# A change to a kernel

A Trainium2 kernel in raw Bass. Each change is traced through the code before it is run; then its result is given, and at the end why.

## The inputs

From the reference program:

~~~python
kernel_name = 'mk_adj_resnorm_d1_adj_r2_10e70f'
_drawn_inputs = setup_inputs
def setup_inputs(seed: int=0):
    np.random.seed(seed)
    _w = jnp.asarray
    def _rec_inputs():
        import jax
        import jax.numpy as jnp
        _gk = jax.random.key(seed)
        x = 7.22e-05 + 1 * jax.random.normal(jax.random.fold_in(_gk, 1), (64, 128, 256), jnp.float32)
        _a = jax.random.bernoulli(jax.random.fold_in(_gk, 2), 0.125, (128, 128))
        _a = jnp.logical_or(_a, jnp.swapaxes(_a, -1, -2))
        _a = jnp.logical_or(_a, jnp.eye(128, dtype=bool))
        _af = _a.astype(jnp.float32)
        _af = _af * jax.random.uniform(jax.random.fold_in(_gk, 3), (128, 128), jnp.float32, 0.05, 0.00390622)
        adj = _af
        return (x, adj)
    x, adj = _rec_inputs()
    def _L0_gnn_setup():
        import jax, jax.numpy as jnp
        import numpy as np
        B, N, D, T = (64, 128, 256, 3)
        def _lin(v, W, b):
            return jnp.einsum('...i,oi->...o', v, W) + b
        key = jax.random.key(seed)
        ks = jax.random.split(key, 12)
        s2 = 1.0 / np.sqrt(2 * D)
        s1 = 1.0 / np.sqrt(D)
        return {'x': jax.random.normal(ks[0], (B, N, D), jnp.float32), 'in_mat': jax.random.uniform(ks[1], (N, N), jnp.float32) / N, 'out_mat': jax.random.uniform(ks[2], (N, N), jnp.float32) / N, 'w3_w': jax.random.normal(ks[3], (D, 2 * D), jnp.float32) * s2, 'w3_b': jnp.zeros((D,), jnp.float32), 'u3_w': jax.random.normal(ks[4], (D, D), jnp.float32) * s1, 'u3_b': jnp.zeros((D,), jnp.float32), 'w4_w': jax.random.normal(ks[5], (D, 2 * D), jnp.float32) * s2, 'w4_b': jnp.zeros((D,), jnp.float32), 'w5_w': jax.random.normal(ks[6], (D, 2 * D), jnp.float32) * s2, 'w5_b': jnp.zeros((D,), jnp.float32), 'u5_w': jax.random.normal(ks[7], (D, D), jnp.float32) * s1, 'u5_b': jnp.zeros((D,), jnp.float32)}
    _L0_gnn_all = _L0_gnn_setup()
    _L0_gnn_in = {k: v for k, v in _L0_gnn_all.items() if k in ('w3_w', 'w3_b', 'u3_w', 'u3_b', 'w4_w', 'w4_b', 'w5_w', 'w5_b', 'u5_w', 'u5_b')}
    del _L0_gnn_all
    return {'x': x, 'adj': adj, 'L0_gnn_w3_w': _L0_gnn_in['w3_w'], 'L0_gnn_w3_b': _L0_gnn_in['w3_b'], 'L0_gnn_u3_w': _L0_gnn_in['u3_w'], 'L0_gnn_u3_b': _L0_gnn_in['u3_b'], 'L0_gnn_w4_w': _L0_gnn_in['w4_w'], 'L0_gnn_w4_b': _L0_gnn_in['w4_b'], 'L0_gnn_w5_w': _L0_gnn_in['w5_w'], 'L0_gnn_w5_b': _L0_gnn_in['w5_b'], 'L0_gnn_u5_w': _L0_gnn_in['u5_w'], 'L0_gnn_u5_b': _L0_gnn_in['u5_b']}
def setup_inputs(seed=0):
    import zlib
    import numpy as np
    out = dict(_drawn_inputs(seed))
    spreads = {'L0_gnn_w3_b': (0.0, 0.442),
     'L0_gnn_u3_b': (0.0, 0.387),
     'L0_gnn_w4_b': (0.0, 0.8),
     'L0_gnn_w5_b': (0.0, 0.1),
     'L0_gnn_u5_b': (0.0, 0.1)}
    factors = {'L0_gnn_w4_w': 3.296}
    for name, (base, spread) in spreads.items():
        noise = np.random.default_rng([zlib.crc32(name.encode()), seed]).standard_normal(out[name].shape)
        drawn = base * np.exp(spread * noise) if base else spread * noise
        out[name] = jnp.asarray(drawn.astype(out[name].dtype))
    for name, factor in factors.items():
        out[name] = (out[name] * factor).astype(out[name].dtype)
    return out
~~~

## The kernel

This version passes the check below.

~~~python
from contextlib import ExitStack
import concourse.bass as bass
from concourse import mybir
F32 = mybir.dt.float32
F32R = mybir.dt.float32r
ALU = mybir.AluOpType
ACT = mybir.ActivationFunctionType
STEPS = 3
SLOTS = 4
P = 128
EPS = 1e-5
def build(nc, x_rows, x_cols, adj_t, w3_t, w4_t, w5_t, u3_t, u5_t, biases, out_rows):
    N, B, D = x_rows.shape
    ROWS = 512
    GB = ROWS // N
    C = D // P
    HB = GB // 2
    HALF = ROWS // 2
    FR = STEPS * SLOTS
    ROUNDS = B // (GB * SLOTS)
    BLK = 32
    QUADS = P // BLK
    NBLK = ROWS // BLK
    DMA = 16
    assert N == P and C == 2 and GB == 4 and ROUNDS * GB * SLOTS == B
    ctx = ExitStack()
    with ctx:
        def sb(name, shape, dt=F32):
            return ctx.enter_context(nc.sbuf_tensor(name, shape, dt))
        def ps(name):
            return ctx.enter_context(nc.psum_tensor(name, [P, 2, ROWS], F32))
        def sem(name):
            return ctx.enter_context(nc.semaphore(name))
        ident = sb("ident", [P, P])
        neg_half = sb("neg_half", [P, GB])
        wide = [sb(f"wide{k}", [P, 2, C, D]) for k in range(3)]
        square = [sb(f"square{k}", [P, C, D]) for k in range(2)]
        wsum = [sb(f"wsum{k}", [P, C, D]) for k in range(3)]
        table_probe = sb("table_probe", [P, GB])
        bias_in = sb("bias_in", [P, 5, C])
        bias = sb("bias", [P, 3, C])
        wt_hi = [sb(f"wt_hi{k}", [P, C, D], F32R) for k in range(5)]
        wt_lo = [sb(f"wt_lo{k}", [P, C, D], F32R) for k in range(5)]
        adjT = sb("adjT", [P, N])
        W3, W4, W5, U3, U5 = range(5)
        BZ, BR, BV = range(3)
        xT = [sb(f"xT{q}", [P, C, ROWS]) for q in range(SLOTS)]
        hT = [sb(f"hT{q}", [P, C, ROWS]) for q in range(SLOTS)]
        hn = [sb(f"hn{q}", [P, C, GB, P]) for q in range(SLOTS)]
        stats = [sb(f"stats{q}", [P, GB, 6]) for q in range(SLOTS)]
        meanvar = [sb(f"meanvar{q}", [P, GB, 2]) for q in range(SLOTS)]
        var_eps = [sb(f"var_eps{q}", [P, GB]) for q in range(SLOTS)]
        neg_mean = [sb(f"neg_mean{q}", [P, GB]) for q in range(SLOTS)]
        rstd = [sb(f"rstd{q}", [P, GB]) for q in range(SLOTS)]
        shift = [sb(f"shift{q}", [P, GB]) for q in range(SLOTS)]
        x_in = [sb(f"x_in{k}", [P, GB, D]) for k in range(2)]
        hb = [sb(f"hb{k}", [P, C, GB, QUADS, BLK]) for k in range(2)]
        z = [sb(f"z{k}", [P, C, ROWS]) for k in range(2)]
        y = [sb(f"y{k}", [P, GB, D]) for k in range(2)]
        hT_hi = sb("hT_hi", [P, C, ROWS], F32R)
        hT_lo = sb("hT_lo", [P, C, ROWS], F32R)
        aT_hi = sb("aT_hi", [P, C, ROWS], F32R)
        aT_lo = sb("aT_lo", [P, C, ROWS], F32R)
        r_sb = sb("r_sb", [P, C, ROWS])
        rh = sb("rh", [P, C, ROWS])
        rh_hi = sb("rh_hi", [P, C, ROWS], F32R)
        rh_lo = sb("rh_lo", [P, C, ROWS], F32R)
        dz = sb("dz", [P, C, ROWS])
        ps_v, ps_a = ps("ps_v"), ps("ps_a")
        ps_g = [ps(f"ps_g{k}") for k in range(2)]
        def f32(t):
            return t.bitcast(F32)
        def half(t, h):
            return t[:, :, h * HALF:(h + 1) * HALF]
        def by_chunk(bank):
            return bank.rearrange("p (c r) -> p c r", c=C)
        def by_batch(bank):
            return bank.rearrange("p (b d) -> p b d", b=HB)
        w_loaded = [sem(f"w_loaded{k}") for k in range(5)]
        adjT_loaded, bias_loaded = sem("adjT_loaded"), sem("bias_loaded")
        ident_zero, ident_ready, neg_half_ready = sem("ident_zero"), sem("ident_ready"), sem("neg_half_ready")
        wsum_ready, bias_ready = sem("wsum_ready"), sem("bias_ready")
        wt_hi_ready, wt_lo_ready = sem("wt_hi_ready"), sem("wt_lo_ready")
        x_loaded = [sem(f"x_loaded{k}") for k in range(2)]
        stored = [sem(f"stored{k}") for k in range(2)]
        xT_loaded = [sem(f"xT_loaded{q}") for q in range(SLOTS)]
        xh_ready = [sem(f"xh_ready{q}") for q in range(SLOTS)]
        moved = [sem(f"moved{q}") for q in range(SLOTS)]
        stats_ready = [sem(f"stats_ready{q}") for q in range(SLOTS)]
        meanvar_ready = [sem(f"meanvar_ready{q}") for q in range(SLOTS)]
        var_eps_ready = [sem(f"var_eps_ready{q}") for q in range(SLOTS)]
        neg_mean_ready = [sem(f"neg_mean_ready{q}") for q in range(SLOTS)]
        rstd_ready = [sem(f"rstd_ready{q}") for q in range(SLOTS)]
        shift_ready = [sem(f"shift_ready{q}") for q in range(SLOTS)]
        normed = [sem(f"normed{q}") for q in range(SLOTS)]
        hb_ready = sem("hb_ready")
        y_transposed = sem("y_transposed")
        hT_hi_ready = sem("hT_hi_ready")
        hT_lo_ready = sem("hT_lo_ready")
        a_ready = sem("a_ready")
        a_hi_ready = sem("a_hi_ready")
        a_lo_ready = sem("a_lo_ready")
        rpre_ready = sem("rpre_ready")
        r_ready = sem("r_ready")
        zpre_ready = sem("zpre_ready")
        z_ready = sem("z_ready")
        rh_ready = sem("rh_ready")
        rh_hi_ready = sem("rh_hi_ready")
        rh_lo_ready = sem("rh_lo_ready")
        vpre_ready = sem("vpre_ready")
        v_ready = sem("v_ready")
        d_ready = sem("d_ready")
        zd_ready = sem("zd_ready")
        h_ready = sem("h_ready")
        pool_passed, dve_passed = sem("pool_passed"), sem("dve_passed")
        def frames(i, j):
            return FR * i + (j + 1)
        def moves(i, j):
            return QUADS ** 2 * DMA * (STEPS * i + j // SLOTS + 1)
        def turn(i, q):
            return SLOTS // 2 * i + (q // 2 + 1)
        def xT_loads(i, q):
            return DMA * (i + (C if q == 0 else 1))
        def frame_before(i, j):
            return (i, j - 1) if j > 0 else (i - 1, FR - 1)
        def two_before(i, j):
            return (i, j - 2) if j >= 2 else (i - 1, j - 2 + FR)
        def h_of(j):
            return xT[j] if j < SLOTS else hT[j % SLOTS]
        PREPARED = (U3, W4, W5, W3, U5)
        SUMMED = {W4: 1, W5: 2, W3: 4}
        def weight(k):
            return square[k - U3] if k in (U3, U5) else wsum[k]
        block = ctx.enter_context(nc.Block())
        @block.sync
        def _(sp):
            def load_cols(i, q, c=slice(0, C)):
                sp.dma_start(xT[q][:, c, :], x_cols[:, bass.ds(SLOTS * i + q, 1), c, :].rearrange("p g c r -> p (g c) r")).then_inc(xT_loaded[q], DMA)
            def load_rows(i, q):
                sp.dma_start(x_in[q % 2][:, :, :],
                             x_rows[:, bass.ds((SLOTS * i + q) * GB, GB), :]).then_inc(x_loaded[q % 2], DMA)
            def load(i, q):
                oi, oq = (i, q - 2) if q >= 2 else (i - 1, q + 2)
                sp.wait_ge(a_ready, 2 * frames(oi, oq))
                load_rows(i, q)
            def move(i, j):
                sp.wait_ge(hb_ready, frames(i, j))
                for n in range(QUADS):
                    for f in range(QUADS):
                        sp.dma_start(hn[j % SLOTS][n * BLK:(n + 1) * BLK, :, :, f * BLK:(f + 1) * BLK],
                                     hb[j % 2][f * BLK:(f + 1) * BLK, :, :, n, :]).then_inc(moved[j % SLOTS], DMA)
            def store(i, q):
                sp.wait_ge(normed[q], GB * (i + 1))
                sp.dma_start(out_rows[:, bass.ds((SLOTS * i + q) * GB, GB), :],
                             y[q % 2][:, :, :]).then_inc(stored[q % 2], DMA)
            def frame(i, j, carry, refill):
                if j < 2:
                    load(i, j + 2)
                if carry and j < SLOTS:
                    store(i - 1, j)
                if carry or j > 0:
                    bi, bj = frame_before(i, j)
                    move(bi, bj)
                    if refill and bj >= FR - SLOTS:
                        load_cols(bi + 1, bj % SLOTS)
            for k in range(2):
                sp.sem_inc(stored[k], DMA)
            wide_in = [w3_t, w4_t, w5_t]
            def load_wide(k):
                sp.dma_start(wide[k][:, :, :, :], wide_in[k]).then_inc(w_loaded[k], DMA)
            sp.dma_start(adjT[:, :], adj_t).then_inc(adjT_loaded, DMA)
            load_rows(0, 0)
            for c in range(C):
                load_cols(0, 0, slice(c, c + 1))
            load_wide(W4)
            load_wide(W5)
            load_wide(W3)
            load_rows(0, 1)
            load_cols(0, 1)
            sp.dma_start(square[1][:, :, :], u5_t).then_inc(w_loaded[U5], DMA)
            load_cols(0, 2)
            load_cols(0, 3)
            EARLY = SLOTS
            for j in range(EARLY):
                frame(0, j, False, False)
            with sp.Fori(1, ROUNDS) as i:
                load(i, 0)
                load(i, 1)
                for j in range(EARLY, FR):
                    frame(i - 1, j, True, True)
                for j in range(EARLY):
                    frame(i, j, True, True)
            last = ROUNDS - 1
            for j in range(EARLY, FR - 1):
                frame(last, j, True, False)
            for q in range(SLOTS - 1):
                store(last, q)
            for hf in range(2):
                part = slice(hf * HB, (hf + 1) * HB)
                sp.wait_ge(normed[SLOTS - 1], GB * last + HB * (hf + 1))
                sp.dma_start(out_rows[:, B - GB + hf * HB:B - GB + (hf + 1) * HB, :],
                             y[1][:, part, :]).then_inc(stored[1], DMA)
            sp.wait_ge(stored[0], DMA * (SLOTS // 2 * ROUNDS + 1))
            sp.wait_ge(stored[1], DMA * (SLOTS // 2 * ROUNDS + 2))
        @block.tensor
        def _(pe):
            def product(dst, lhs_hi, lhs_lo, rhs_hi, rhs_lo, first, last):
                nc.tensor.matmul(dst, lhs_lo, rhs_hi, start=first, stop=False, skip_group_check=True)
                nc.tensor.matmul(dst, lhs_hi, rhs_lo, start=False, stop=False, skip_group_check=True)
                return nc.tensor.matmul(dst, lhs_hi, rhs_hi, start=False, stop=last, skip_group_check=True)
            def dense(dst, k, oc, hi, lo, start, stop):
                for kc in range(C):
                    cols = slice(oc * P, (oc + 1) * P)
                    done = product(dst[:, oc, :], wt_hi[k][:, kc, cols], wt_lo[k][:, kc, cols],
                                   hi[:, kc, :], lo[:, kc, :], start and kc == 0, stop and kc == C - 1)
                return done
            def aggregate(i, j):
                q = j % SLOTS
                if j < SLOTS:
                    pe.wait_ge(x_loaded[q % 2], DMA * turn(i, q))
                else:
                    pe.wait_ge(moved[q], moves(i, j - SLOTS))
                for hf in range(2):
                    bank = by_chunk(ps_a[:, hf, :])
                    for bb in range(HB):
                        b = hf * HB + bb
                        for c in range(C):
                            h_nodes = x_in[q % 2][:, b, c * P:(c + 1) * P] if j < SLOTS else hn[q][:, c, b, :]
                            done = nc.tensor.matmul(bank[:, c, bb * N:(bb + 1) * N], h_nodes,
                                                    adjT[:, :], start=True, stop=True)
                    done.then_inc(a_ready, 1)
            def u_product(i, j):
                pe.wait_ge(hT_hi_ready, C * frames(i, j))
                pe.wait_ge(hT_lo_ready, C * frames(i, j))
                for oc in range(C):
                    dense(ps_g[j % 2], U3, oc, hT_hi, hT_lo, True, False)
            def first_half(i, j, carry):
                aggregate(i, j)
                if carry or j >= 2:
                    pe.wait_ge(z_ready, C * frames(*two_before(i, j)))
                u_product(i, j)
            def gate_r(i, j):
                pe.wait_ge(a_hi_ready, 2 * frames(i, j))
                pe.wait_ge(a_lo_ready, 2 * frames(i, j))
                for oc in range(C):
                    dense(ps_g[j % 2], W4, oc, aT_hi, aT_lo, False, True).then_inc(rpre_ready, 1)
            def gate_z(i, j):
                for oc in range(C):
                    pe.wait_ge(r_ready, C * frames(i, j) - 1 + oc)
                    dense(ps_g[j % 2], W3, oc, aT_hi, aT_lo, False, True).then_inc(zpre_ready, 1)
            def value(i, j, carry):
                for oc in range(C):
                    if carry or j > 0:
                        pe.wait_ge(d_ready, C * frames(*frame_before(i, j)) - 1 + oc)
                    dense(ps_v, W5, oc, aT_hi, aT_lo, True, False)
            def second_half(i, j, carry):
                gate_r(i, j)
                value(i, j, carry)
                gate_z(i, j)
            def candidate(i, j):
                pe.wait_ge(rh_hi_ready, C * frames(i, j))
                pe.wait_ge(rh_lo_ready, C * frames(i, j))
                for oc in range(C):
                    dense(ps_v, U5, oc, rh_hi, rh_lo, False, True).then_inc(vpre_ready, 1)
            def weight_ready(k):
                pe.wait_ge(wt_hi_ready, PREPARED.index(k) + 1)
                pe.wait_ge(wt_lo_ready, PREPARED.index(k) + 1)
            def keep_warm(n):
                for _ in range(n):
                    nc.tensor.transpose(ps_g[0][:, 0, 0:P], ident[:, :], ident[:, :])
            def first_round():
                pe.wait_ge(ident_ready, 1)
                keep_warm(24)
                pe.wait_ge(adjT_loaded, DMA)
                aggregate(0, 0)
                keep_warm(8)
                weight_ready(U3)
                u_product(0, 0)
                weight_ready(W4)
                gate_r(0, 0)
                weight_ready(W5)
                value(0, 0, False)
                weight_ready(W3)
                gate_z(0, 0)
                first_half(0, 1, False)
                weight_ready(U5)
                candidate(0, 0)
                for j in range(1, FR):
                    second_half(0, j, False)
                    if j < FR - 1:
                        first_half(0, j + 1, False)
                        candidate(0, j)
            first_round()
            with nc.Fori(1, ROUNDS, engines=(pe.engine,), hint_back_edge=True) as i:
                first_half(i, 0, True)
                candidate(i - 1, FR - 1)
                for j in range(FR):
                    second_half(i, j, True)
                    if j < FR - 1:
                        first_half(i, j + 1, True)
                        candidate(i, j)
            def output(q, c, dst):
                for b in range(GB):
                    done = nc.tensor.transpose(by_batch(dst[:, b // HB, :])[:, b % HB, c * P:(c + 1) * P],
                                               hT[q][:, c, b * N:(b + 1) * N], ident[:, :])
                    if c == C - 1 and b % HB == HB - 1:
                        done.then_inc(y_transposed, 1)
            last = ROUNDS - 1
            pe.wait_ge(a_lo_ready, 2 * frames(last, FR - 1))
            for c in range(C):
                pe.wait_ge(h_ready, C * frames(last, FR - 2) - 1 + c)
                output(SLOTS - 2, c, ps_a)
            candidate(last, FR - 1)
            pe.wait_ge(z_ready, C * frames(last, FR - 2))
            for c in range(C):
                pe.wait_ge(h_ready, C * frames(last, FR - 1) - 1 + c)
                output(SLOTS - 1, c, ps_g[0])
        @block.scalar
        def _(act):
            def split_first_half(i, j):
                for hf in range(2):
                    a_high(i, j, hf)
            def a_high(i, j, hf):
                act.wait_ge(a_ready, 2 * frames(i, j) - 1 + hf)
                nc.scalar.copy(half(aT_hi, hf), by_chunk(ps_a[:, hf, :])).then_inc(a_hi_ready, 1)
            def h_high(i, j, c):
                if j < SLOTS:
                    act.wait_ge(xT_loaded[j], xT_loads(i, j))
                else:
                    act.wait_ge(h_ready, C * frames(i, j - SLOTS) - 1 + c)
                nc.scalar.copy(hT_hi[:, c, :], h_of(j)[:, c, :]).then_inc(hT_hi_ready, 1)
            def tanh_v(i, j):
                for oc in range(C):
                    act.wait_ge(vpre_ready, C * frames(i, j) - 1 + oc)
                    nc.scalar.activation(ps_v[:, oc, :], ps_v[:, oc, :], ACT.Tanh,
                                         bias=bias[:, BV, oc:oc + 1]).then_inc(v_ready, 1)
            def normalise(i, q):
                act.wait_ge(shift_ready[q], i + 1)
                act.wait_ge(stored[q % 2], DMA * turn(i, q))
                for b in range(GB):
                    nc.scalar.activation(y[q % 2][:, b, :].rearrange("p (c f) -> p c f", c=C),
                                         hn[q][:, :, b, :], ACT.Identity, bias=shift[q][:, b:b + 1],
                                         scale=rstd[q][:, b:b + 1]).then_inc(normed[q], 1)
            def frame(i, j, carry, following, first=False):
                if carry or j > 0:
                    tanh_v(*frame_before(i, j))
                if j == FR - 1:
                    normalise(i, 0)
                elif carry and j < SLOTS - 1:
                    normalise(i - 1, j + 1)
                for oc in range(C):
                    if following and not first:
                        h_high(*following, oc)
                    act.wait_ge(rpre_ready, C * frames(i, j) - 1 + oc)
                    nc.scalar.activation(r_sb[:, oc, :], ps_g[j % 2][:, oc, :], ACT.Sigmoid,
                                         bias=bias[:, BR, oc:oc + 1]).then_inc(r_ready, 1)
                    if first and oc == 0:
                        weight_high(W3)
                for oc in range(C):
                    act.wait_ge(rh_ready, C * frames(i, j) - 1 + oc)
                    nc.scalar.copy(rh_hi[:, oc, :], rh[:, oc, :]).then_inc(rh_hi_ready, 1)
                for oc in range(C):
                    act.wait_ge(zpre_ready, C * frames(i, j) - 1 + oc)
                    if (carry or j >= 2) and oc == 0:
                        act.wait_ge(zd_ready, C * frames(i, j - 2))
                    nc.scalar.activation(z[j % 2][:, oc, :], ps_g[j % 2][:, oc, :], ACT.Sigmoid,
                                         bias=bias[:, BZ, oc:oc + 1]).then_inc(z_ready, 1)
                if first:
                    for oc in range(C):
                        h_high(*following, oc)
                    weight_high(U5)
                if following:
                    split_first_half(*following)
            def weight_high(k):
                if k in SUMMED:
                    act.wait_ge(wsum_ready, SUMMED[k])
                else:
                    act.wait_ge(w_loaded[k], DMA)
                nc.scalar.copy(wt_hi[k][:, :, :], weight(k)[:, :, :]).then_inc(wt_hi_ready, 1)
            act.dma_start(square[0][:, :, :], u3_t).then_inc(w_loaded[U3], DMA)
            act.dma_start(bias_in[:, :, :], biases).then_inc(bias_loaded, DMA)
            act.wait_ge(neg_half_ready, 1)
            nc.scalar.activation(table_probe[:, :], neg_half[:, :], ACT.Sigmoid)
            weight_high(U3)
            h_high(0, 0, 0)
            h_high(0, 0, 1)
            for hf in range(2):
                a_high(0, 0, hf)
            weight_high(W4)
            weight_high(W5)
            act.wait_ge(bias_ready, 3)
            frame(0, 0, False, (0, 1), first=True)
            for j in range(1, FR - 1):
                frame(0, j, False, (0, j + 1))
            with act.Fori(1, ROUNDS) as i:
                frame(i - 1, FR - 1, False, (i, 0))
                for j in range(FR - 1):
                    frame(i, j, True, (i, j + 1))
            last = ROUNDS - 1
            frame(last, FR - 1, False, None)
            tanh_v(last, FR - 1)
            normalise(last, 1)
            q = SLOTS - 2
            act.wait_ge(shift_ready[q], ROUNDS)
            act.wait_ge(stored[0], DMA * turn(last, q))
            for b in range(GB):
                nc.scalar.activation(y[0][:, b, :], by_batch(ps_a[:, b // HB, :])[:, b % HB, :], ACT.Identity,
                                     bias=shift[q][:, b:b + 1], scale=rstd[q][:, b:b + 1]).then_inc(normed[q], 1)
            q = SLOTS - 1
            act.wait_ge(stored[1], DMA * turn(last, q))
            for hf in range(2):
                act.wait_ge(shift_ready[q], last + 1 + hf)
                for b in range(hf * HB, (hf + 1) * HB):
                    nc.scalar.activation(y[1][:, b, :], by_batch(ps_g[0][:, hf, :])[:, b % HB, :], ACT.Identity,
                                         bias=shift[q][:, b:b + 1], scale=rstd[q][:, b:b + 1]).then_inc(normed[q], 1)
        @block.vector
        def _(dve):
            def statistics(i, q):
                dve.wait_ge(moved[q], moves(i, FR - SLOTS + q))
                for b in range(GB):
                    nc.vector.bn_stats(stats[q][:, b, :], hn[q][:, :, b, :]).then_inc(stats_ready[q], 1)
                dve.wait_ge(stats_ready[q], GB * (i + 1))
                dve.sem_inc(dve_passed, 1)
                for b in range(GB):
                    nc.vector.bn_aggr(meanvar[q][:, b, :], stats[q][:, b, :]).then_inc(meanvar_ready[q], 1)
            def transpose_blocks(i, j, again):
                dve.wait_ge(h_ready, C * frames(i, j))
                if again:
                    bi, bj = (i, j - 2) if j >= 2 else (i - 1, j - 2 + FR)
                    dve.wait_ge(moved[bj % SLOTS], moves(bi, bj))
                nc.vector.transpose(hb[j % 2][:, :, :, :, :].rearrange("p c b n f -> p (c b n f)"),
                                    hT[j % SLOTS][:, :, :].rearrange("p c r -> p (c r)")).then_inc(hb_ready, 1)
            def a_low(i, j, hf):
                dve.wait_ge(a_hi_ready, 2 * frames(i, j) - 1 + hf)
                nc.vector.tensor_tensor(half(aT_lo, hf), by_chunk(ps_a[:, hf, :]), f32(half(aT_hi, hf)),
                                        ALU.subtract).then_inc(a_lo_ready, 1)
            def v_minus_h(i, j, c):
                dve.wait_ge(v_ready, C * frames(i, j) - 1 + c)
                nc.vector.tensor_tensor(dz[:, c, :], ps_v[:, c, :], h_of(j)[:, c, :],
                                        ALU.subtract).then_inc(d_ready, 1)
            def times_z(i, j, c):
                dve.wait_ge(d_ready, C * frames(i, j) - 1 + c)
                nc.vector.tensor_tensor(dz[:, c, :], dz[:, c, :], z[j % 2][:, c, :],
                                        ALU.mult).then_inc(zd_ready, 1)
            def new_h(i, j, c):
                dve.wait_ge(zd_ready, C * frames(i, j) - 1 + c)
                base = h_of(j)
                if j >= FR - SLOTS:
                    base = xT[j % SLOTS]
                    dve.wait_ge(xh_ready[j % SLOTS], i + 1)
                nc.vector.tensor_tensor(hT[j % SLOTS][:, c, :], dz[:, c, :], base[:, c, :],
                                        ALU.add).then_inc(h_ready, 1)
            def times_r(i, j, c):
                dve.wait_ge(r_ready, C * frames(i, j) - 1 + c)
                nc.vector.tensor_tensor(rh[:, c, :], r_sb[:, c, :], h_of(j)[:, c, :],
                                        ALU.mult).then_inc(rh_ready, 1)
            def rh_low(i, j, c):
                dve.wait_ge(rh_hi_ready, C * frames(i, j) - 1 + c)
                nc.vector.tensor_tensor(rh_lo[:, c, :], rh[:, c, :], f32(rh_hi[:, c, :]),
                                        ALU.subtract).then_inc(rh_lo_ready, 1)
            def h_low(i, j, c):
                dve.wait_ge(hT_hi_ready, C * frames(i, j) - 1 + c)
                nc.vector.tensor_tensor(hT_lo[:, c, :], h_of(j)[:, c, :], f32(hT_hi[:, c, :]),
                                        ALU.subtract).then_inc(hT_lo_ready, 1)
            def frame(i, j, carry, following, first=False):
                before = carry or j > 0
                if before:
                    bi, bj = frame_before(i, j)
                    v_minus_h(bi, bj, 0)
                    times_z(bi, bj, 0)
                    v_minus_h(bi, bj, 1)
                    new_h(bi, bj, 0)
                    times_z(bi, bj, 1)
                    new_h(bi, bj, 1)
                for c in range(C):
                    times_r(i, j, c)
                    if first and c == 0:
                        weight_low(W3)
                    if following and not first:
                        h_low(*following, c)
                rh_low(i, j, 0)
                rh_low(i, j, 1)
                if first:
                    for c in range(C):
                        h_low(*following, c)
                    weight_low(U5)
                if before and following:
                    transpose_blocks(bi, bj, carry or bj >= 2)
                if j >= FR - 2:
                    statistics(i, j - (FR - 2))
                elif carry and j < SLOTS - 2:
                    statistics(i - 1, j + 2)
                if following:
                    for hf in range(2):
                        a_low(*following, hf)
            def sum_halves(k):
                dve.wait_ge(w_loaded[k], DMA)
                nc.vector.tensor_tensor(wsum[k][:, :, :], wide[k][:, 0, :, :], wide[k][:, 1, :, :],
                                        ALU.add).then_inc(wsum_ready, 1)
            def subtract_r():
                dve.wait_ge(wsum_ready, SUMMED[W3] - 1)
                nc.vector.tensor_tensor(wsum[W3][:, :, :], wsum[W3][:, :, :], wsum[W4][:, :, :],
                                        ALU.subtract).then_inc(wsum_ready, 1)
            def weight_low(k):
                dve.wait_ge(wt_hi_ready, PREPARED.index(k) + 1)
                nc.vector.tensor_tensor(wt_lo[k][:, :, :], weight(k)[:, :, :], f32(wt_hi[k][:, :, :]),
                                        ALU.subtract).then_inc(wt_lo_ready, 1)
            weight_low(U3)
            for c in range(C):
                h_low(0, 0, c)
            sum_halves(W4)
            for hf in range(2):
                a_low(0, 0, hf)
            weight_low(W4)
            dve.wait_ge(bias_loaded, DMA)
            for b, (l, r) in ((BZ, (0, 1)), (BR, (2, 1)), (BV, (3, 4))):
                nc.vector.tensor_tensor(bias[:, b, :], bias_in[:, l, :], bias_in[:, r, :],
                                        ALU.add).then_inc(bias_ready, 1)
            sum_halves(W5)
            weight_low(W5)
            sum_halves(W3)
            subtract_r()
            frame(0, 0, False, (0, 1), first=True)
            for j in range(1, FR - 1):
                frame(0, j, False, (0, j + 1))
            with dve.Fori(1, ROUNDS) as i:
                frame(i - 1, FR - 1, True, (i, 0))
                for j in range(FR - 1):
                    frame(i, j, True, (i, j + 1))
            last = ROUNDS - 1
            frame(last, FR - 1, True, None)
            def last_statistics(q, src, hf):
                dve.wait_ge(y_transposed, 2 * (q - (SLOTS - 2)) + hf + 1)
                for b in range(hf * HB, (hf + 1) * HB):
                    nc.vector.bn_stats(stats[q][:, b, :],
                                       by_batch(src[:, hf, :])[:, b % HB, :]).then_inc(stats_ready[q], 1)
                dve.wait_ge(stats_ready[q], GB * last + HB * (hf + 1))
                for b in range(hf * HB, (hf + 1) * HB):
                    nc.vector.bn_aggr(meanvar[q][:, b, :], stats[q][:, b, :]).then_inc(meanvar_ready[q], 1)
            last_statistics(SLOTS - 2, ps_a, 0)
            last_statistics(SLOTS - 2, ps_a, 1)
            for c in range(C):
                v_minus_h(last, FR - 1, c)
                times_z(last, FR - 1, c)
                new_h(last, FR - 1, c)
            last_statistics(SLOTS - 1, ps_g[0], 0)
            last_statistics(SLOTS - 1, ps_g[0], 1)
        @block.gpsimd
        def _(pool):
            def add_x(i, q):
                pool.wait_ge(h_ready, C * frames(i, FR - 2 * SLOTS + q))
                nc.gpsimd.tensor_tensor(xT[q][:, :, :], xT[q][:, :, :], hT[q][:, :, :],
                                        ALU.add).then_inc(xh_ready[q], 1)
            def scale_and_shift(i, q, part=slice(0, GB), nth=1, in_loop=True):
                pool.wait_ge(meanvar_ready[q], GB * i + part.stop)
                if in_loop:
                    pool.sem_inc(pool_passed, 1)
                nc.gpsimd.tensor_scalar(var_eps[q][:, part], meanvar[q][:, part, 1], EPS, None,
                                        ALU.add).then_inc(var_eps_ready[q], 1)
                nc.gpsimd.tensor_scalar(neg_mean[q][:, part], meanvar[q][:, part, 0], -1.0, None,
                                        ALU.mult).then_inc(neg_mean_ready[q], 1)
                pool.wait_ge(var_eps_ready[q], i + nth)
                nc.gpsimd.tensor_tensor(rstd[q][:, part], var_eps[q][:, part], neg_half[:, part],
                                        ALU.pow).then_inc(rstd_ready[q], 1)
                pool.wait_ge(rstd_ready[q], i + nth)
                pool.wait_ge(neg_mean_ready[q], i + nth)
                nc.gpsimd.tensor_tensor(shift[q][:, part], neg_mean[q][:, part], rstd[q][:, part],
                                        ALU.mult).then_inc(shift_ready[q], 1)
            nc.gpsimd.memset(ident[:, :], 0.0).then_inc(ident_zero, 1)
            pool.wait_ge(ident_zero, 1)
            nc.gpsimd.affine_select(out=ident[:, :], in_=ident[:, :], compare_op=ALU.not_equal, fill=1.0,
                                    base=0, pattern=[[-1, P]], channel_multiplier=1).then_inc(ident_ready, 1)
            nc.gpsimd.memset(neg_half[:, :], -0.5).then_inc(neg_half_ready, 1)
            pool.wait_ge(neg_half_ready, 1)
            for q in range(SLOTS):
                add_x(0, q)
            with pool.Fori(1, ROUNDS) as i:
                for q in range(SLOTS):
                    scale_and_shift(i - 1, q)
                for q in range(SLOTS):
                    add_x(i, q)
            last = ROUNDS - 1
            for q in range(SLOTS - 1):
                scale_and_shift(last, q, in_loop=False)
            for hf in range(2):
                scale_and_shift(last, SLOTS - 1, slice(hf * HB, (hf + 1) * HB), hf + 1, in_loop=False)
def kernel(**inputs):
    import numpy as np
    import concourse.bacc as bacc
    from concourse.bass_utils import run_bass_kernel_spmd
    x, adj = np.asarray(inputs["x"]), np.asarray(inputs["adj"])
    B, N, D = x.shape
    C, GB = D // P, 4
    def w(name):
        return np.asarray(inputs[f"L0_gnn_{name}_w"])
    def features_first(a, parts):
        return a.T.reshape(parts, C, P, D).transpose(2, 0, 1, 3)
    bias_names = ("w3", "u3", "w4", "w5", "u5")
    laid = {
        "x_rows": x.transpose(1, 0, 2),
        "x_cols": x.reshape(B // GB, GB * N, C, P).transpose(3, 0, 2, 1),
        "adj_t": adj.T,
        "w3_t": features_first(w("w3"), 2),
        "w4_t": features_first(w("w4"), 2),
        "w5_t": features_first(w("w5"), 2),
        "u3_t": features_first(w("u3"), 1)[:, 0],
        "u5_t": features_first(w("u5"), 1)[:, 0],
        "biases": np.stack([np.asarray(inputs[f"L0_gnn_{k}_b"]).reshape(C, P) for k in bias_names]).transpose(2, 0, 1),
    }
    nc = bacc.Bacc("TRN2", target_bir_lowering=False, num_devices=1)
    arrays, args = {}, []
    for name, a in laid.items():
        a = np.ascontiguousarray(a)
        arrays[f"in_{name}"] = a
        args.append(nc.dram_tensor(f"in_{name}", a.shape, mybir.dt.from_np(a.dtype), kind="ExternalInput").ap())
    args.append(nc.dram_tensor("out", (N, B, D), F32, kind="ExternalOutput").ap())
    build(nc, *args)
    result = run_bass_kernel_spmd(nc, [arrays], core_ids=[0])
    return np.ascontiguousarray(np.asarray(result.results[0]["out"]).transpose(1, 0, 2))
~~~

## The check

Each version is built for the chip and then run in the instruction-level simulator with its race detector on. The run must end, and the outputs must be finite and agree with the reference within bounds. A version can fail by a data race, a semaphore race, a deadlock, NaN or inf, wrong values, a read of memory that it has not written, or a refusal by the build. The simulator fills memory that was never written with NaN and refuses most reads of bytes that still belong to an earlier tile.

## Change 1, to the kernel above

~~~diff
--- before.py
+++ after.py
@@ -57,6 +57,7 @@
         hb = [sb(f"hb{k}", [P, C, GB, QUADS, BLK]) for k in range(2)]
         z = [sb(f"z{k}", [P, C, ROWS]) for k in range(2)]
         y = [sb(f"y{k}", [P, GB, D]) for k in range(2)]
+        y_tail = sb("y_tail", [P, GB, D])
         hT_hi = sb("hT_hi", [P, C, ROWS], F32R)
         hT_lo = sb("hT_lo", [P, C, ROWS], F32R)
         aT_hi = sb("aT_hi", [P, C, ROWS], F32R)
@@ -112,6 +113,9 @@
         d_ready = sem("d_ready")
         zd_ready = sem("zd_ready")
         h_ready = sem("h_ready")
+        tail_zpre, tail_z, tail_zd, tail_h = sem("tail_zpre"), sem("tail_z"), sem("tail_zd"), sem("tail_h")
+        tail_normed = [sem(f"tail_normed{hf}") for hf in range(2)]
+        tail_stored = sem("tail_stored")
         pool_passed, dve_passed = sem("pool_passed"), sem("dve_passed")
         def frames(i, j):
             return FR * i + (j + 1)
@@ -193,15 +197,16 @@
             last = ROUNDS - 1
             for j in range(EARLY, FR - 1):
                 frame(last, j, True, False)
-            for q in range(SLOTS - 1):
+            for q in (0, 2, 1):
                 store(last, q)
             for hf in range(2):
                 part = slice(hf * HB, (hf + 1) * HB)
-                sp.wait_ge(normed[SLOTS - 1], GB * last + HB * (hf + 1))
+                sp.wait_ge(tail_normed[hf], HB)
                 sp.dma_start(out_rows[:, B - GB + hf * HB:B - GB + (hf + 1) * HB, :],
-                             y[1][:, part, :]).then_inc(stored[1], DMA)
+                             y_tail[:, part, :]).then_inc(tail_stored, DMA)
             sp.wait_ge(stored[0], DMA * (SLOTS // 2 * ROUNDS + 1))
-            sp.wait_ge(stored[1], DMA * (SLOTS // 2 * ROUNDS + 2))
+            sp.wait_ge(stored[1], DMA * (SLOTS // 2 * ROUNDS))
+            sp.wait_ge(tail_stored, DMA * 2)
         @block.tensor
         def _(pe):
             def product(dst, lhs_hi, lhs_lo, rhs_hi, rhs_lo, first, last):
@@ -256,7 +261,8 @@
             def second_half(i, j, carry):
                 gate_r(i, j)
                 value(i, j, carry)
-                gate_z(i, j)
+                if j < FR - 1:
+                    gate_z(i, j)
             def candidate(i, j):
                 pe.wait_ge(rh_hi_ready, C * frames(i, j))
                 pe.wait_ge(rh_lo_ready, C * frames(i, j))
@@ -292,6 +298,7 @@
                         candidate(0, j)
             first_round()
             with nc.Fori(1, ROUNDS, engines=(pe.engine,), hint_back_edge=True) as i:
+                gate_z(i - 1, FR - 1)
                 first_half(i, 0, True)
                 candidate(i - 1, FR - 1)
                 for j in range(FR):
@@ -306,15 +313,27 @@
                     if c == C - 1 and b % HB == HB - 1:
                         done.then_inc(y_transposed, 1)
             last = ROUNDS - 1
+            def last_output(c, hf):
+                bank = by_batch(ps_g[0][:, hf, :])
+                for bb in range(HB):
+                    b = hf * HB + bb
+                    done = nc.tensor.transpose(bank[:, bb, c * P:(c + 1) * P],
+                                               hT[SLOTS - 1][:, c, b * N:(b + 1) * N], ident[:, :])
+                if c == C - 1:
+                    done.then_inc(y_transposed, 1)
             pe.wait_ge(a_lo_ready, 2 * frames(last, FR - 1))
             for c in range(C):
                 pe.wait_ge(h_ready, C * frames(last, FR - 2) - 1 + c)
                 output(SLOTS - 2, c, ps_a)
             candidate(last, FR - 1)
+            gate_z(last, FR - 1)
             pe.wait_ge(z_ready, C * frames(last, FR - 2))
-            for c in range(C):
-                pe.wait_ge(h_ready, C * frames(last, FR - 1) - 1 + c)
-                output(SLOTS - 1, c, ps_g[0])
+            pe.wait_ge(tail_h, 1)
+            for hf in range(2):
+                last_output(0, hf)
+            for hf in range(2):
+                pe.wait_ge(tail_h, hf + 2)
+                last_output(1, hf)
         @block.scalar
         def _(act):
             def split_first_half(i, j):
@@ -397,22 +416,39 @@
                 for j in range(FR - 1):
                     frame(i, j, True, (i, j + 1))
             last = ROUNDS - 1
-            frame(last, FR - 1, False, None)
-            tanh_v(last, FR - 1)
-            normalise(last, 1)
+            j = FR - 1
+            tanh_v(last, j - 1)
+            normalise(last, 0)
+            for oc in range(C):
+                act.wait_ge(rpre_ready, C * frames(last, j) - 1 + oc)
+                nc.scalar.activation(r_sb[:, oc, :], ps_g[1][:, oc, :], ACT.Sigmoid,
+                                     bias=bias[:, BR, oc:oc + 1]).then_inc(r_ready, 1)
+            for oc in range(C):
+                act.wait_ge(rh_ready, C * frames(last, j) - 1 + oc)
+                nc.scalar.copy(rh_hi[:, oc, :], rh[:, oc, :]).then_inc(rh_hi_ready, 1)
+            tanh_v(last, j)
+            def last_z(oc, rows):
+                act.wait_ge(zpre_ready, C * frames(last, j) - 1 + oc)
+                nc.scalar.activation(z[1][:, oc, rows], ps_g[1][:, oc, rows], ACT.Sigmoid,
+                                     bias=bias[:, BZ, oc:oc + 1]).then_inc(tail_z, 1)
             q = SLOTS - 2
             act.wait_ge(shift_ready[q], ROUNDS)
             act.wait_ge(stored[0], DMA * turn(last, q))
             for b in range(GB):
                 nc.scalar.activation(y[0][:, b, :], by_batch(ps_a[:, b // HB, :])[:, b % HB, :], ACT.Identity,
                                      bias=shift[q][:, b:b + 1], scale=rstd[q][:, b:b + 1]).then_inc(normed[q], 1)
+                if b == 1:
+                    last_z(0, slice(0, ROWS))
+                    for hf in range(2):
+                        last_z(1, slice(hf * HALF, (hf + 1) * HALF))
+            normalise(last, 1)
             q = SLOTS - 1
-            act.wait_ge(stored[1], DMA * turn(last, q))
-            for hf in range(2):
+            for hf, batches in enumerate(((0, 1), (2,))):
                 act.wait_ge(shift_ready[q], last + 1 + hf)
-                for b in range(hf * HB, (hf + 1) * HB):
-                    nc.scalar.activation(y[1][:, b, :], by_batch(ps_g[0][:, hf, :])[:, b % HB, :], ACT.Identity,
-                                         bias=shift[q][:, b:b + 1], scale=rstd[q][:, b:b + 1]).then_inc(normed[q], 1)
+                for b in batches:
+                    nc.scalar.activation(y_tail[:, b, :], by_batch(ps_g[0][:, hf, :])[:, b % HB, :], ACT.Identity,
+                                         bias=shift[q][:, b:b + 1], scale=rstd[q][:, b:b + 1])\
+                      .then_inc(tail_normed[hf], 1)
         @block.vector
         def _(dve):
             def statistics(i, q):
@@ -528,7 +564,17 @@
                 for j in range(FR - 1):
                     frame(i, j, True, (i, j + 1))
             last = ROUNDS - 1
-            frame(last, FR - 1, True, None)
+            j = FR - 1
+            v_minus_h(last, j - 1, 0)
+            times_z(last, j - 1, 0)
+            v_minus_h(last, j - 1, 1)
+            new_h(last, j - 1, 0)
+            times_z(last, j - 1, 1)
+            new_h(last, j - 1, 1)
+            for c in range(C):
+                times_r(last, j, c)
+            rh_low(last, j, 0)
+            rh_low(last, j, 1)
             def last_statistics(q, src, hf):
                 dve.wait_ge(y_transposed, 2 * (q - (SLOTS - 2)) + hf + 1)
                 for b in range(hf * HB, (hf + 1) * HB):
@@ -537,14 +583,30 @@
                 dve.wait_ge(stats_ready[q], GB * last + HB * (hf + 1))
                 for b in range(hf * HB, (hf + 1) * HB):
                     nc.vector.bn_aggr(meanvar[q][:, b, :], stats[q][:, b, :]).then_inc(meanvar_ready[q], 1)
-            last_statistics(SLOTS - 2, ps_a, 0)
-            last_statistics(SLOTS - 2, ps_a, 1)
+            for hf in range(2):
+                last_statistics(SLOTS - 2, ps_a, hf)
+            statistics(last, 1)
             for c in range(C):
-                v_minus_h(last, FR - 1, c)
-                times_z(last, FR - 1, c)
-                new_h(last, FR - 1, c)
-            last_statistics(SLOTS - 1, ps_g[0], 0)
-            last_statistics(SLOTS - 1, ps_g[0], 1)
+                v_minus_h(last, j, c)
+            def last_h(c, rows, nth):
+                dve.wait_ge(d_ready, C * frames(last, j) - 1 + c)
+                dve.wait_ge(tail_z, nth)
+                nc.vector.tensor_tensor(dz[:, c, rows], dz[:, c, rows], z[1][:, c, rows], ALU.mult).then_inc(tail_zd, 1)
+                dve.wait_ge(tail_zd, nth)
+                dve.wait_ge(xh_ready[SLOTS - 1], last + 1)
+                nc.vector.tensor_tensor(hT[SLOTS - 1][:, c, rows], dz[:, c, rows], xT[SLOTS - 1][:, c, rows],
+                                        ALU.add).then_inc(tail_h, 1)
+            last_h(0, slice(0, ROWS), 1)
+            for hf in range(2):
+                last_h(1, slice(hf * HALF, (hf + 1) * HALF), hf + 2)
+            q = SLOTS - 1
+            for hf in range(2):
+                last_statistics(q, ps_g[0], hf)
+            b = GB - 1
+            dve.wait_ge(rstd_ready[q], last + 2)
+            nc.vector.tensor_scalar(y_tail[:, b, :], by_batch(ps_g[0][:, 1, :])[:, b % HB, :],
+                                    meanvar[q][:, b, 0:1], rstd[q][:, b:b + 1],
+                                    ALU.subtract, ALU.mult).then_inc(tail_normed[1], 1)
         @block.gpsimd
         def _(pool):
             def add_x(i, q):
@@ -580,7 +642,7 @@
                 for q in range(SLOTS):
                     add_x(i, q)
             last = ROUNDS - 1
-            for q in range(SLOTS - 1):
+            for q in (0, 2, 1):
                 scale_and_shift(last, q, in_loop=False)
             for hf in range(2):
                 scale_and_shift(last, SLOTS - 1, slice(hf * HB, (hf + 1) * HB), hf + 1, in_loop=False)
~~~

### Trace

1. The diff in order.
   - `y_tail`: new SBUF buffer, 4 KiB per partition.
   - Seven new semaphores: `tail_zpre`, `tail_z`, `tail_zd`, `tail_h`, `tail_normed[0..1]`, `tail_stored`.
   - SP tail: stores in order 0, 2, 1. The last slot is stored from `y_tail`, and the final waits change.
   - PE: `gate_z` of frame 11 leaves `second_half` and goes to the top of the loop body. In the tail it follows `candidate`.
   - PE tail: `last_output` writes `ps_g[0]` by half.
   - ACT tail: frame 11 is unrolled with tanh before z, z goes in three pieces, and slot 3 covers batches 0, 1, 2.
   - DVE tail: frame 11 is unrolled, `last_h` runs in pieces, and batch 3 is normalised by `tensor_scalar`.
   - Pool tail: order 0, 2, 1.

2. Space. Large buffers are about 158 KiB before the change, so 4 KiB more stays far below 208 KiB. Named semaphores go from 79 to 86, of the 256 on the core, of which some are reserved. `tail_zpre` is unused, which harms nothing.

3. Does the moved `gate_z` keep every product once and in order? FR=12 and ROUNDS=4. Round 0 ends with `gate_r(0,11)`, `value(0,11)`. Trip i=1 begins with `gate_z(i - 1, FR - 1)`, then `first_half(1,0)`: the old sequence. Trip 3 starts with `gate_z(2,11)` and ends without `gate_z(3,11)`, which the tail issues. It adds onto `ps_g[1]`. Between `gate_r(3,11)` and it, PE writes only `ps_v` and `ps_a`, so no start flag touches the banks of `ps_g[1]`. Closed.

4. Can the PE tail hang? `candidate(last,11)` needs `rh_hi_ready` and `rh_lo_ready` at 96. ACT copies `rh_hi` before any new tail wait, and DVE runs `rh_low` before `last_statistics`. `gate_z` needs `r_ready` 95 and 96, both given earlier. `z_ready` need only reach C*47=94, which frame 10 supplies; frame 11 now increments `tail_z` instead. Closed.

5. ACT frame 11 lost `act.wait_ge(zd_ready, C * frames(i, j - 2))`. Can `last_z` overwrite `z[1]` while `times_z(last,9)` reads it? ACT waits for `rh_ready` 95 and 96, from `times_r(last,11)`. DVE issued that after `new_h(last,9,c)`, whose `dve.wait_ge(zd_ready, ...)` saw frame 9's multiplication complete. The order is transitive. Closed.

6. Cross-engine cycle for slot 2. DVE waits for `y_transposed` 1 and 2. PE gives them after `h_ready` 93 and 94, from `new_h(last,10,c)`, already issued. Pool takes slot 0 (statistics from frame 10), then slot 2, then slot 1, and DVE produces 2 before 1. ACT's `shift_ready[2]` wait for 4 is met. `statistics(last,1)` waits for the move of frame 9, issued by SP in frame 10 before any tail store. No cycle.

7. Store counts. `stored[0]` starts with one DMA unit, gains six in rounds 0 to 2, and `store(last,0)` makes 8. ACT's `turn(3,2)` is 8, so `y[0]` is free. `store(last,2)` makes 9, and the final wait is 2*4+1=9. `stored[1]` is 1+6=7 when `normalise(last,1)` asks for `turn(3,1)`=7. One store gives 8, the final wait. `tail_stored` collects two DMAs and is waited only at 32, the full sum. Closed.

8. `last_h` pieces. `tail_z` 1 is chunk 0, all rows; 2 and 3 are chunk 1, rows 0:256 and 256:512. `last_h` uses nth 1, 2, 3 on the same rows and waits for `d_ready` 95 or 96, then `tail_zd`. It adds `xT[3]` after `xh_ready[3]` reaches 4. PE reads chunk 0 at `tail_h` 1, batches 0 and 1 of chunk 1 at 2, and batches 2 and 3 at 3. The values match the old `new_h`.

9. Does `last_output` meet a reader in its bank? `ps_g[0][:, 0]` is finished when `y_transposed` reaches 3, and PE then writes only bank 1. `last_statistics(3, ps_g[0], 0)` waits for 3, and half 1 waits for 4. ACT's batches 0 and 1 use bank 0 after `shift_ready[3]` reaches 4, which follows DVE's statistics of that bank. PE and the readers remain separated.

10. The new DVE operands. `tensor_scalar` has one PSUM tensor input and two fp32 `[P,1]` SBUF scalars, and writes fp32 to SBUF. It computes (x - mean) * rstd, the same quantity as x*rstd + shift. `rstd_ready[3]` is 3 after the loop, 4 and 5 after the two halves; the wait is `last + 2`=5. Pool's earlier wait on `meanvar_ready[3]` proves the mean has landed. `tail_normed[1]` gets one increment from ACT and one from DVE, and SP waits for 2, so neither can satisfy it alone. All of `y_tail` is written before its DMAs.

11. What orders the two reads of half 1? ACT reads batch 2:
    `by_batch(ps_g[0][:, hf, :])[:, b % HB, :]` with hf=1, b=2, columns 0:256 of `ps_g[0][:, 1]`.
    DVE reads batch 3:
    `by_batch(ps_g[0][:, 1, :])[:, b % HB, :]`, columns 256:512. A row of 512 fp32 is 2 KiB, exactly one bank, and both reads span all 128 partitions. The bytes are disjoint, but the bank is one.

12. ACT waits for `shift_ready[q]` = `last + 1 + hf` = 5. DVE waits for `rstd_ready[q]` = 5. Both descend from Pool's half-1 chain: rstd completes, then the shift multiplication completes. ACT waits for nothing from the DVE `tensor_scalar`, and DVE waits for nothing from ACT's activation. `tail_normed[1]` is read only by SP. So the pair is unordered in both directions.

13. Can they overlap in practice? DVE becomes ready one short Pool operation before ACT. By the VectorE cycle table a PSUM read of 256 elements takes about (120+256)/0.96, near 390 ns. Overlap is plausible, though ACT finishing batches 0 and 1 late could shift it. The Trainium skill's PSUM page says any two different engines on one bank and quadrant collide, ScalarE read against VectorE read included and with disjoint columns too; readers mostly receive wrong data.

14. Does the old code contain the same pairing? Old slot 3 was normalised by ACT alone, after DVE's statistics of that bank. `a_low` waits for `a_hi_ready`, and `v_minus_h` waits for `v_ready`. Slot 2 in `ps_a` is read by ACT only after all four `meanvar_ready[2]` increments. The unordered same-bank pair is new.

15. Weighing. Loop, counts, arithmetic, space and liveness hold. The one fault found is the same-bank read of `ps_g[0][:, 1]` by ACT batch 2 and DVE batch 3, with no semaphore between them. Both are reads, so a checker that considers only writes would let it through, and the numbers would then be right. The forecast is a PSUM bank conflict reported as a race, with real doubt on that point.

Verdict before the run: it fails with a data race (chance of passing: 40 in 100).

### Result

The version failed with a data race.

~~~text
PsumBankConflict: PSUM bank conflict (core 0): Activation READ(ps_g0) and the earlier DVE READ(ps_g0) both use PSUM bank 5, partitions 0-31, and nothing orders them: the earlier instruction is DVE instruction #861 and engine Activation is only synchronized with DVE instructions through #860.
Prior Instruction I-4489 : DVE TensorScalarPtr wait:S[rstd_ready3]>=5 out=[dt.float32@y_tail_set+768:[[1024, 128], [1, 256]]] in=[dt.float32@ps_g0_set+768:[[1024, 128], [1, 256]], dt.float32@meanvar3_set+6:[[8, 128], [1, 1]], dt.float32@rstd3_set+3:[[4, 128], [1, 1]]] op0=AluOpType.subtract reverse0=False op1=AluOpType.mult reverse1=False apply_transpose=False is_tensor_scalar_addr=False is_scalar_tensor_tensor=False is_tensor_tensor_scan=False negate_second_output=False  update:S[tail_normed1]++1
Current Instruction I-3490 : ACT Activation wait:S[shift_ready3]>=5 out=[dt.float32@y_tail_set+512:[[1024, 128], [1, 256]]] in=[dt.float32@ps_g0_set+512:[[1024, 128], [1, 256]], dt.float32@shift3_set+2:[[4, 128], [1, 1]], dt.float32@rstd3_set+2:[[4, 128], [1, 1]], 0] func=ActivationFunctionType.Identity  update:S[tail_normed1]++1
~~~

## Trying a fix

Steps 11 to 13 found this fault: bank 5 is `ps_g[0][:, 1]`, DVE #861 is the batch 3 `tensor_scalar` (offset 768), and the Activation read at 512 is batch 2. ACT's `shift_ready[3]` wait reaches only DVE #860, so ACT must wait for `tail_normed[1]`.

~~~diff
--- before.py
+++ after.py
@@ -446,4 +446,6 @@
             for hf, batches in enumerate(((0, 1), (2,))):
                 act.wait_ge(shift_ready[q], last + 1 + hf)
+                if hf == 1:
+                    act.wait_ge(tail_normed[1], 1)
                 for b in batches:
                     nc.scalar.activation(y_tail[:, b, :], by_batch(ps_g[0][:, hf, :])[:, b % HB, :], ACT.Identity,
~~~

Before batch 2, only the DVE `tensor_scalar` can have raised `tail_normed[1]`, so a count of 1 proves that its read of bank 5 is complete. ACT's own increment follows the wait, and SP still waits for 2. DVE needs only `rstd_ready[3]` at 5, which does not depend on that ACT read, so no cycle arises. The other tail banks appear ordered; a second, hidden fault is the remaining risk. Chance of passing: 92 in 100.

The patched version passed the check.

The pass confirms that the wait on `tail_normed[1]` closes the reported conflict and that no second fault was hidden behind it; the patched version was not run on a chip. The patch cures the fault: ACT reads batch 2 only after DVE has finished batch 3. It gives up the overlap of those two reads but keeps the split between engines. The opposite order, DVE waiting for ACT's increment before the `tensor_scalar`, is another place to mend.

## Why change 1 failed

The deciding rule is that one bank and quadrant is never open to two unordered engines, even when both only read disjoint columns. It comes from the message and the Trainium skill's PSUM page. Before the change, ACT alone normalised slot 3, behind DVE's statistics. A chip would be exposed too: that page measures such read collisions with an error and mostly wrong data. Whether these two reads overlap in time was not run.

The trace in hindsight. The forecast was right. Steps 11 and 12 decided it, and step 14 correctly found no such unordered pair in the old tail. The result settles the doubt in steps 13 and 15: the checker counts two unordered reads as a bank conflict and needs no measured overlap. The patched version passed with one wait between the two readers, which bears this out. How far the reads would overlap on a chip stays open.

To carry over. When a change hands part of one PSUM tile's evacuation to a second engine, map each slice to its bank and 32-partition quadrants. Where two slices share both, look for a wait, or a chain of waits through other engines, that starts one engine's access only after the other's has completed, even if both only read and their columns differ. Two waits on the same third engine do not by themselves order the readers.
